# A change to a kernel

A Trainium2 kernel in raw Bass. Each change is traced through the code before it is run; then its result is given, and at the end why.

## The inputs

The reference program's inputs, by name, type and shape:

~~~text
x: float32 [2, 256, 64, 64]
L0_conv_gn_weight: float32 [256]
L0_conv_gn_bias: float32 [256]
L0_conv_qkv_weight: float32 [768, 256]
L0_conv_qkv_bias: float32 [768]
L0_conv_proj_weight: float32 [256, 256]
L0_conv_proj_bias: float32 [256]
L1_conv_gamma0: float32 [256]
L1_conv_beta0: float32 [256]
L1_conv_w0: float32 [256, 256, 3, 3]
L1_conv_gamma1: float32 [256]
L1_conv_beta1: float32 [256]
L1_conv_w1: float32 [256, 256, 3, 3]
~~~

## The kernel

This version passes the check below. Parts that the changes do not touch are left out, as marked.

~~~python
from contextlib import ExitStack
import numpy as np
import concourse.bass as bass
from concourse import mybir
ALU = mybir.AluOpType
ACT = mybir.ActivationFunctionType
F32 = mybir.dt.float32
F16 = mybir.dt.float16
AX = mybir.AxisListType
RMAX = bass.bass_isa.ReduceOp.max
P = 128
B, C, H, W = 2, 256, 64, 64
CB = C // P
HEADS = 4
HD = C // HEADS
GROUPS = 32
N = H * W
TB = 512
NB = N // TB
KT = N // P
QT = TB // P
UNITS = 2 * QT * NB
PBUF = 4
TAPS = 9
PW = W + 2
CR = 2 * TB // W
CT = CR * W
BLOCKS = H // CR
EPS = 1e-5
GN_EPS = BN_EPS = EPS
SHIFT = 32768.0
RANGE = 4096.0
GN_MAX = float(np.sqrt(C // GROUPS * N))
BN_MAX = float(np.sqrt(B * N))
GW, GB, QKVB, PB, BN0, BN1 = 0, 2, 4, 10, 12, 16
NPAR = 20
IDENT, GAVG, MASK = 0, P, 2 * P
NCONST = 2 * P + TB
POOL_TILES = {False: [kt for kt in range(KT) if kt % 4 != 3], True: [0, 1] + list(range(6, KT - 4, 3))}
DVE_TILES = {last: [kt for kt in range(KT) if kt not in POOL_TILES[last]] for last in (False, True)}
DVE_ADDS = {last: len(DVE_TILES[last]) for last in (False, True)}
POOL_ADDS = {last: len(POOL_TILES[last]) - 1 for last in (False, True)}
THREE = [kt for kt in range(16) if kt % 4 in (2, 3)]
LAST_UNIT = (UNITS - len(THREE)) // 2 - 1
ROWS_AT = LAST_UNIT + 2
def units_of(kt):
    first = 2 * kt + sum(t < kt for t in THREE)
    if kt in THREE:
        return [first], [first + 1], [first + 2]
    return ([first], [], [first + 1]) if first < UNITS else ([], [], [])
PER_BATCH = 2 * (NB - 2) + NB
NORM_PARTS = {kt: n for n, kt in enumerate((15, 17, 18, 19, 21, 22, 23, 25))}
NP = len(NORM_PARTS)
def adds_until(kt, last):
    if kt in DVE_TILES[last]:
        return DVE_TILES[last].index(kt) + 1
    return max(POOL_TILES[last].index(kt), 1)
def adds_before(adds, pair, qb):
    return pair * ((NB - 1) * adds[False] + adds[True]) + qb * adds[False]
class Shared:
    pass
def build(nc, x, qkv_t, proj_t, w0_t, w1_t, par_d, const_d, out):
    x1_d = nc.dram_tensor("x1_scratch", (B, CB, P, N), F32, kind="Internal").ap()
    with ExitStack() as top:
        def sem(name):
            return top.enter_context(nc.semaphore(name))
        def sb(stack, name, shape, dt=F32):
            return stack.enter_context(nc.sbuf_tensor(name, shape, dt))
        ps = top.enter_context(nc.psum_tensor("ps", [P, 8, TB], F32))
        ps_s = ps[:, 0:4, :].rearrange("p (s h) n -> p s h n", s=2)
        ps_max = ps[:, 4:6, :]
        ps_o = ps[:, 6, :]
        ps_misc = ps[:, 7, :]
        par = sb(top, "par", [P, NPAR])
        const = sb(top, "const", [P, NCONST])
        signs0 = sb(top, "signs0", [P, CB, TAPS, C], F16)
        wf = sb(top, "wf", [P, TAPS * C])
        wsum = sb(top, "wsum", [P, 2, CB])
        y_tile = sb(top, "y_tile", [P, 2, CB, TB])
        proj_w = sb(top, "proj_w", [P, CB, C])
        ones = sb(top, "ones", [P, P])
        gn_a = sb(top, "gn_a", [P, B * CB])
        gn_b = sb(top, "gn_b", [P, B * CB])
        bound = sb(top, "bound", [P, 4])
        fscale = sb(top, "fscale", [P, 4])
        exp_scale = sb(top, "exp_scale", [P, 1])
        qk_bias = sb(top, "qk_bias", [P, 4])
        proj_bias = sb(top, "proj_bias", [P, CB])
        bn_st = sb(top, "bn_st", [P, CB, B * NB, 6])
        xt = sb(top, "xt", [P, 2, CB, TB])
        x_used = sem("x_used")
        x_in = [sem("x_in0"), sem("x_in1")]
        y_out = [sem("y_out0"), sem("y_out1")]
        pv_done = sem("pv_done")
        proj_ready = sem("proj_ready")
        w_staged = sem("w_staged")
        wf_in, sign_done, wsum_ready = sem("wf_in"), sem("sign_done"), sem("wsum_ready")
        g = Shared()
        g.ps, g.ps_s, g.ps_max, g.ps_o, g.ps_misc, g.par, g.const = ps, ps_s, ps_max, ps_o, ps_misc, par, const
        g.signs0, g.wf, g.wsum, g.y_tile = signs0, wf, wsum, y_tile
        g.y_out, g.w_staged, g.wf_in, g.sign_done, g.wsum_ready = y_out, w_staged, wf_in, sign_done, wsum_ready
        g.proj_w, g.ones, g.gn_a, g.gn_b, g.bound, g.fscale = proj_w, ones, gn_a, gn_b, bound, fscale
        g.exp_scale, g.qk_bias, g.proj_bias, g.bn_st, g.xt = exp_scale, qk_bias, proj_bias, bn_st, xt
        g.x_used, g.x_in, g.pv_done, g.proj_ready = x_used, x_in, pv_done, proj_ready
        with ExitStack() as first:
            g.own = [slice(0, HD), slice(HD, P)]
            g.other = [slice(HD, P), slice(0, HD)]
            g.k2 = [sb(first, f"k2{h}", [P, N], F16) for h in "ab"]
            g.q2 = [sb(first, f"q2{h}", [P, N], F16) for h in "ab"]
            g.wst = sb(first, "wst", [P, CB, 3, P])
            g.y32 = sb(first, "y32", [P, 2, 2, TB])
            g.xn = sb(first, "xn", [P, 2, CB, TB])
            g.xn_in = [sem("xn_in0"), sem("xn_in1")]
            prologue(nc, x, qkv_t, proj_t, w0_t, par_d, const_d, g)
            attention(nc, x, qkv_t, w0_t, x1_d, g)
        convolutions(nc, x1_d, w1_t, out, g)
def sign_weights(nc, act, g, signs, layer, c):
    act.wait_ge(g.wf_in, 16 * (c + (layer * CB + 1)))
    nc.scalar.activation(signs[:, bass.ds(c, 1)].rearrange("p c t o -> p (c t o)"), g.wf[:],
                         ACT.Sign).then_inc(g.sign_done, 1)
    act.wait_ge(g.sign_done, c + (layer * CB + 1))
    nc.scalar.activation(g.wf[:], g.wf[:], ACT.Abs,
                         accum_out=g.wsum[:, layer, bass.ds(c, 1)]).then_inc(g.wsum_ready, 1)
def prologue(nc, x, qkv_t, proj_t, w0_t, par_d, const_d, g):
    par, const, ones = g.par, g.const, g.ones
    with ExitStack() as ctx:
        def sem(name):
            return ctx.enter_context(nc.semaphore(name))
        def sb(name, shape, dt=F32):
            return ctx.enter_context(nc.sbuf_tensor(name, shape, dt))
        xf = sb("xf", [P, B * CB, N])
        wq = sb("wq", [P, 2, CB, 3, P])
        wq_abs = sb("wq_abs", [P, 2, CB, 3, P])
        gn_st = sb("gn_st", [P, B * CB, NB, 6])
        mv = sb("mv", [P, B * CB, 2])
        mvg = sb("mvg", [P, B * CB, 2])
        dev = sb("dev", [P, B * CB])
        var = sb("var", [P, B * CB])
        std = sb("std", [P, B * CB])
        tmp = sb("tmp", [P, B * CB])
        apar = sb("apar", [P, NPAR])
        xnb = sb("xnb", [P, CB])
        cbound = sb("cbound", [P, 2, CB])
        qkb = sb("qkb", [P, 4])
        loc = sb("loc", [P, 4])
        rb = sb("rb", [P, 4])
        par_in, const_in, wq_in, proj_in = sem("par_in"), sem("const_in"), sem("wq_in"), sem("proj_in")
        xf_in = [sem(f"xf_in{i}") for i in range(B * CB)]
        small = sem("small")
        wq_abs_ready, std_ready = sem("wq_abs_ready"), sem("std_ready")
        xnb_ready, mv_ready, dev_ready, var_ready = sem("xnb_ready"), sem("mv_ready"), sem("dev_ready"), sem("var_ready")
        loc_ready, bound_ready = sem("loc_ready"), sem("bound_ready")
        pool_set = sem("pool_set")
        small_mm, gmean_mm, gdev_mm = sem("small_mm"), sem("gmean_mm"), sem("gdev_mm")
        block = ctx.enter_context(nc.Block())
        @block.sync
        def _(sp):
            for i in range(B * CB):
                sp.dma_start(xf[:, i, :], x[i // CB, i % CB]).then_inc(xf_in[i], 16)
            for s in range(2):
                sp.dma_start(g.xn[:, s], x[0, :, :, s * TB:(s + 1) * TB].rearrange("c p n -> p c n")).then_inc(
                    g.xn_in[s], 16)
            sp.dma_start(g.wst[:].rearrange("p c j o -> p (c j o)"), qkv_t[0]).then_inc(g.w_staged, 16)
            sp.dma_start(g.wf[:], w0_t[0]).then_inc(g.wf_in, 16)
        @block.scalar
        def _(act):
            act.dma_start(wq[:].rearrange("p h c j o -> p h (c j o)"),
                          qkv_t.rearrange("h p n -> p h n")).then_inc(wq_in, 16)
            act.dma_start(par[:], par_d).then_inc(par_in, 16)
            act.dma_start(g.proj_w[:], proj_t.rearrange("c p o -> p c o")).then_inc(proj_in, 16)
            act.dma_start(const[:], const_d).then_inc(const_in, 16)
            act.wait_ge(wq_in, 16)
            nc.scalar.activation(wq_abs[:], wq[:], ACT.Abs).then_inc(wq_abs_ready, 1)
            act.wait_ge(var_ready, 1)
            nc.scalar.activation(std[:], var[:], ACT.Sqrt).then_inc(std_ready, 1)
        @block.gpsimd
        def _(pool):
            nc.gpsimd.memset(ones[:], 1.0).then_inc(pool_set, 1)
            pool.wait_ge(pool_set, 1)
            for h in range(2):
                nc.gpsimd.memset(g.q2[h][g.other[h], :], 0.0).then_inc(pool_set, 1)
                nc.gpsimd.memset(g.k2[h][g.other[h], :], 0.0).then_inc(pool_set, 1)
            pool.wait_ge(pool_set, 5)
            for h in range(2):
                s0 = g.other[h].start
                nc.gpsimd.memset(g.k2[h][s0:s0 + QT, :], SHIFT).then_inc(pool_set, 1)
            pool.wait_ge(pool_set, 7)
            pool.wait_ge(loc_ready, 1)
            nc.gpsimd.partition_all_reduce(g.bound[:], loc[:], P, RMAX).then_inc(bound_ready, 1)
        @block.tensor
        def _(pe):
            mm = nc.tensor.matmul
            pe.wait_ge(wq_abs_ready, 1)
            pe.wait_ge(xnb_ready, 1)
            for j in range(2):
                for hp in range(2):
                    for c in range(CB):
                        mm(g.ps_misc[:, 2 * j + hp:2 * j + hp + 1], wq_abs[:, hp, c, j, :], xnb[:, c:c + 1],
                           start=(c == 0), stop=(c == CB - 1))
            pe.wait_ge(proj_in, 16)
            for m in range(CB):
                for c in range(CB):
                    last = mm(g.ps_misc[:, 4 + m:5 + m], g.proj_w[:, c, m * P:(m + 1) * P],
                              par[:, QKVB + 4 + c:QKVB + 5 + c], start=(c == 0), stop=(c == CB - 1))
            last.then_inc(small_mm, 1)
            pe.wait_ge(const_in, 16)
            pe.wait_ge(mv_ready, 1)
            mm(g.ps[:, 1, 0:2 * B * CB], const[:, GAVG:GAVG + P], mv[:].rearrange("p a b -> p (a b)"),
               start=True, stop=True).then_inc(gmean_mm, 1)
            pe.wait_ge(dev_ready, 1)
            mm(g.ps[:, 2, 0:B * CB], const[:, GAVG:GAVG + P], dev[:], start=True, stop=True).then_inc(gdev_mm, 1)
            pe.sem_inc(g.pv_done, 1)
            pe.sem_inc(g.proj_ready, 4)
        @block.vector
        def _(dve):
            steps = [0]
            def step(ins):
                steps[0] += 1
                ins.then_inc(small, 1)
                dve.wait_ge(small, steps[0])
            v = nc.vector
            dve.wait_ge(par_in, 16)
            step(v.scalar_tensor_tensor(out=apar[:], in0=par[:], scalar=-1.0, in1=par[:], op0=ALU.mult, op1=ALU.max))
            v.scalar_tensor_tensor(out=xnb[:], in0=apar[:, GW:GW + 2], scalar=GN_MAX, in1=apar[:, GB:GB + 2],
                                   op0=ALU.mult, op1=ALU.add).then_inc(xnb_ready, 1)
            bn = apar[:, BN0:BN0 + 8].rearrange("p (l k c) -> p l k c", l=2, k=2)
            step(v.scalar_tensor_tensor(out=cbound[:], in0=bn[:, :, 0, :], scalar=BN_MAX, in1=bn[:, :, 1, :],
                                        op0=ALU.mult, op1=ALU.add))
            def stats(i):
                dve.wait_ge(xf_in[i], 16)
                for n in range(NB):
                    last = v.bn_stats(gn_st[:, i, n, :], xf[:, i, n * TB:(n + 1) * TB])
                step(last)
                return v.bn_aggr(mv[:, i, :], gn_st[:, i].rearrange("p n s -> p (n s)"))
            for i in range(B * CB):
                last = stats(i)
            last.then_inc(mv_ready, 1)
            dve.wait_ge(small_mm, 1)
            step(v.tensor_tensor(qkb[:], g.ps_misc[:, 0:4], apar[:, QKVB:QKVB + 4], ALU.add))
            step(v.tensor_tensor(g.proj_bias[:], g.ps_misc[:, 4:6], par[:, PB:PB + 2], ALU.add))
            step(v.tensor_reduce(loc[:, 0:2], qkb[:].rearrange("p (j h) -> p j h", j=2), AX.X, ALU.max))
            v.tensor_reduce(loc[:, 2:4], cbound[:], AX.X, ALU.max).then_inc(loc_ready, 1)
            dve.wait_ge(gmean_mm, 1)
            step(v.tensor_copy(mvg[:].rearrange("p a b -> p (a b)"), g.ps[:, 1, 0:2 * B * CB]))
            step(v.tensor_tensor(tmp[:], mv[:, :, 0], mvg[:, :, 0], ALU.subtract))
            v.tensor_tensor(dev[:], tmp[:], tmp[:], ALU.mult).then_inc(dev_ready, 1)
            dve.wait_ge(bound_ready, 1)
            step(v.tensor_scalar(g.bound[:], g.bound[:], 1e-6, None, ALU.max))
            step(v.reciprocal(rb[:], g.bound[:]))
            step(v.tensor_scalar(g.fscale[:], rb[:], RANGE, None, ALU.mult))
            step(v.tensor_scalar(g.exp_scale[:], g.bound[:, 0:1], g.bound[:, 1:2], 1.0 / (RANGE * RANGE * HD ** 0.5),
                                 ALU.mult, ALU.mult))
            step(v.tensor_scalar(g.qk_bias[:, 0:2], par[:, QKVB:QKVB + 2], g.fscale[:, 0:1], None, ALU.mult))
            step(v.tensor_scalar(g.qk_bias[:, 2:4], par[:, QKVB + 2:QKVB + 4], g.fscale[:, 1:2], None, ALU.mult))
            dve.wait_ge(gdev_mm, 1)
            v.scalar_tensor_tensor(out=var[:], in0=g.ps[:, 2, 0:B * CB], scalar=GN_EPS, in1=mvg[:, :, 1],
                                   op0=ALU.add, op1=ALU.add).then_inc(var_ready, 1)
            dve.wait_ge(std_ready, 1)
            step(v.reciprocal(var[:], std[:]))
            for b in range(B):
                s = slice(b * CB, (b + 1) * CB)
                step(v.tensor_tensor(g.gn_a[:, s], var[:, s], par[:, GW:GW + 2], ALU.mult))
                step(v.tensor_tensor(tmp[:, s], mvg[:, s, 0], g.gn_a[:, s], ALU.mult))
                step(v.tensor_tensor(g.gn_b[:, s], par[:, GB:GB + 2], tmp[:, s], ALU.subtract))
            dve.sem_inc(g.x_used, 2)
def attention(nc, x, qkv_t, w0_t, x1_d, g):
    xt, y32, wst, x1t = g.xt, g.y32, g.wst, g.y_tile
    k2, q2, own, other, xn = g.k2, g.q2, g.own, g.other, g.xn
    ident = g.const[:, IDENT:IDENT + P]
    mask = g.const[0:QT, MASK:MASK + TB].rearrange("p (a n) -> p a n", a=QT)
    with ExitStack() as ctx:
        def sem(name):
            return ctx.enter_context(nc.semaphore(name))
        def sb(name, shape, dt=F32):
            return ctx.enter_context(nc.sbuf_tensor(name, shape, dt))
        k1 = [sb(f"k1{h}", [P, N], F16) for h in "ab"]
        q1 = [sb(f"q1{h}", [P, N], F16) for h in "ab"]
        vals = sb("vals", [P, KT, P])
        prob = sb("prob", [P, PBUF, 2 * TB])
        acc_dve = sb("acc_dve", [P, 2 * TB])
        acc_pool = sb("acc_pool", [P, 2 * TB])
        tot = sb("tot", [P, 2 * TB])
        o_raw = sb("o_raw", [P, TB])
        rec = sb("rec", [P, TB])
        o_all = sb("o_all", [P, CB, N])
        pair_bias = sb("pair_bias", [P, 2])
        pair_gn = sb("pair_gn", [P, 2, CB])
        m_part = sb("m_part", [P, UNITS])
        m_max = sb("m_max", [P, 2 * QT])
        m_neg = sb("m_neg", [P, 2 * QT])
        ps_v = [g.ps_o, g.ps_misc]
        xn_ready = sem("xn_ready")
        xn_begun = sem("xn_begun")
        y_ready = sem("y_ready")
        hi_ready = sem("hi_ready")
        qhi_copied = sem("qhi_copied")
        qlo_done, klo_done = sem("qlo_done"), sem("klo_done")
        v_copied = sem("v_copied")
        s_ready = sem("s_ready")
        exp_done = sem("exp_done")
        dve_add, pool_add = sem("dve_add"), sem("pool_add")
        tot_ready = sem("tot_ready")
        sum_ready = sem("sum_ready")
        o_copied = sem("o_copied")
        rec_done = sem("rec_done")
        norm_done = sem("norm_done")
        mx_ready, mx_used = sem("mx_ready"), sem("mx_used")
        m_max_done = sem("m_max_done")
        m_neg_ready = sem("m_neg_ready")
        m_rows = sem("m_rows")
        q2_ready = sem("q2_ready")
        out_ready = sem("out_ready")
        x1_ready = sem("x1_ready")
        bias_ready = sem("bias_ready")
        x1_used = sem("x1_used")
        block = ctx.enter_context(nc.Block())
        def cols(i, n=TB):
            return bass.ds(i * n, n)
        @block.sync
        def _(sp):
            def load(src, b, n, s, used):
                sp.wait_ge(g.x_used, used)
                sp.dma_start(xt[:, s], src[b, :, :, cols(n)].rearrange("c p n -> p c n")).then_inc(g.x_in[s], 16)
            def store(b, n, s):
                sp.wait_ge(x1_ready, (b * NB + n + 3) * CB)
                sp.dma_start(x1_d[b, :, :, cols(n)].rearrange("c p n -> p c n"), x1t[:, s]).then_inc(g.y_out[s], 16)
            for b in range(B):
                before = b * PER_BATCH
                for hp in range(2):
                    pair = b * 2 + hp
                    with sp.Fori(1, NB // 2) as n2:
                        for s in range(2):
                            load(x, b, n2 * 2 + s, s, n2 * 2 + (before + hp * (NB - 2) + s - 1))
                    if pair < B * 2 - 1:
                        sp.wait_ge(g.proj_ready, 4 + (pair + 1) * (3 * NB))
                        sp.dma_start(wst[:].rearrange("p c j o -> p (c j o)"),
                                     qkv_t[1 - hp]).then_inc(g.w_staged, 16)
                        for s in range(2):
                            sp.dma_start(xn[:, s], x[(pair + 1) // 2, :, :, s * TB:(s + 1) * TB].rearrange(
                                "c p n -> p c n")).then_inc(g.xn_in[s], 16)
                before += 2 * (NB - 2)
                for s in range(2):
                    load(x, b, s, s, 1 + s + before)
                with sp.Fori(1, NB // 2) as n2:
                    for s in range(2):
                        load(x, b, n2 * 2 + s, s, n2 * 2 + (before + 1 + s))
                        store(b, (n2 - 1) * 2 + s, s)
                if b < B - 1:
                    sp.wait_ge(g.wsum_ready, b + 1)
                    sp.dma_start(g.wf[:], w0_t[b + 1]).then_inc(g.wf_in, 16)
                for s in range(2):
                    store(b, NB - 2 + s, s)
        @block.gpsimd
        def _(pool):
            def split(b, hp, n2, s):
                pn = (b * 2 + hp) * NB + n2 * 2 + s
                pool.wait_ge(g.pv_done, 1 + (b * 2 + hp) * (NB * KT))
                pool.wait_ge(hi_ready, pn * 2 + 1)
                for h in range(2):
                    nc.gpsimd.tensor_tensor(q2[h][own[h], cols(n2 * 2 + s)], y32[own[h], s, 0],
                                            q1[h][own[h], cols(n2 * 2 + s)], ALU.subtract).then_inc(qlo_done, 1)
            def split_k(b, hp, n2, s):
                pn = (b * 2 + hp) * NB + n2 * 2 + s
                pool.wait_ge(hi_ready, pn * 2 + 2)
                for h in range(2):
                    nc.gpsimd.tensor_tensor(k1[h][own[h], cols(n2 * 2 + s)], y32[own[h], s, 1],
                                            k2[h][own[h], cols(n2 * 2 + s)], ALU.subtract).then_inc(klo_done, 1)
            def normalize_input(b, hp, n2, s):
                pn = (b * 2 + hp) * NB + n2 * 2 + s
                pool.wait_ge(g.x_in[s], b * (8 * PER_BATCH) + hp * (8 * (NB - 2)) + n2 * 16)
                pool.wait_ge(g.proj_ready, 1 + pn * 3)
                pool.wait_ge(qlo_done, 2 + 2 * pn)
                pool.wait_ge(klo_done, 2 * pn)
                pool.sem_inc(xn_begun, 1)
                for c in range(CB):
                    nc.gpsimd.tensor_scalar(xn[:, s, c], xt[:, s, c], pair_gn[:, 0, c:c + 1], pair_gn[:, 1, c:c + 1],
# ... lines 377 to 418 left out
        def _(act):
            def project(b, hp, n2, s):
                pn = (b * 2 + hp) * NB + n2 * 2 + s
                for j in range(2):
                    act.wait_ge(g.proj_ready, 4 + pn * 3 + j + 1)
                    act.wait_ge(klo_done if j else qlo_done, 2 + 2 * pn)
                    nc.scalar.activation(y32[:, s, j], g.ps_s[:, s, j], ACT.Identity,
                                         bias=pair_bias[:, j:j + 1],
                                         scale=g.fscale[:, j:j + 1]).then_inc(y_ready, 1)
                    act.wait_ge(y_ready, 4 + pn * 2 + (j + 1))
                    for h in range(2):
                        for dst in ((k2[h][own[h]], k1[h][other[h]]) if j else (q1[h][own[h]],)):
                            last = nc.scalar.activation(dst[:, cols(n2 * 2 + s)], y32[own[h], s, j], ACT.Copy)
                    last.then_inc(hi_ready, 1)
            def softmax(pair, qb, first, last=False):
                it = pair * NB + qb
                for kt in range(KT):
                    act.wait_ge(s_ready, it * KT + (kt + 1))
                    if kt >= PBUF or not first:
                        act.wait_ge(g.pv_done, 1 + it * KT + (kt - PBUF + 1))
                        old, of_last = (kt - PBUF) % KT, last and kt >= PBUF
                        adder, adds = (dve_add, DVE_ADDS) if old in DVE_TILES[of_last] else (pool_add, POOL_ADDS)
                        n = adds_until(old, of_last) - (0 if kt >= PBUF else adds[False])
                        act.wait_ge(adder, adds_before(adds, pair, qb) + n)
                    nc.scalar.activation(prob[:, kt % PBUF], g.ps_s[:, kt % 2].rearrange("p h n -> p (h n)"),
                                         ACT.Exp, scale=g.exp_scale[:]).then_inc(exp_done, 1)
                    if kt == 0 and not first:
                        copy_output(it)
                if last:
                    copy_output(it + 1)
            def copy_output(blocks):
                act.wait_ge(g.pv_done, 1 + blocks * KT)
                act.wait_ge(norm_done, blocks * NP)
                nc.scalar.activation(o_raw[:], g.ps_o, ACT.Copy).then_inc(o_copied, 1)
            act.sem_inc(o_copied, 1)
            act.sem_inc(y_ready, 4)
            with act.Fori(0, B) as b:
                with act.Fori(0, 2) as hp:
                    it0 = (b * 2 + hp) * NB
                    for j, gn in enumerate((g.gn_a, g.gn_b)):
                        nc.scalar.activation(pair_gn[:, j], gn[:, bass.ds(b * CB, CB)], ACT.Copy)
                    for j in range(2):
                        last = nc.scalar.activation(pair_bias[:, j:j + 1], g.qk_bias[:, bass.ds(hp + 2 * j, 1)], ACT.Copy)
                    last.then_inc(bias_ready, 1)
                    act.wait_ge(bias_ready, b * 2 + hp + 1)
                    for s in range(2):
                        act.wait_ge(g.xn_in[s], 16 * (b * 2 + hp + 1))
                        for c in range(CB):
                            nc.scalar.activation(xn[:, s, c], xn[:, s, c], ACT.Identity, bias=pair_gn[:, 1, c:c + 1],
                                                 scale=pair_gn[:, 0, c:c + 1]).then_inc(xn_ready, 1)
                    act.wait_ge(g.pv_done, 1 + it0 * KT)
                    with act.Fori(0, NB // 2) as n2:
                        for s in range(2):
                            project(b, hp, n2, s)
                    softmax(b * 2 + hp, 0, True)
                    with act.Fori(1, NB - 1) as qb:
                        softmax(b * 2 + hp, qb, False)
                    softmax(b * 2 + hp, NB - 1, False, True)
                sign_weights(nc, act, g, g.signs0, 0, b)
# ... lines 478 to 507 left out
            def first_maxima(it, n2, s, units):
                if units[0] == 0:
                    pe.wait_ge(qhi_copied, 2 * (it + n2 * 2 + s + 1))
                    pe.wait_ge(klo_done, 2 * (it + n2 * 2 + s + 3))
                for n in units:
                    h, t = n // QT, n % QT
                    pe.wait_ge(mx_used, 1 + it * UNITS + (n2 * 2 + s) * (2 * QT) + n)
                    mm(g.ps_max[:, n % 2], q1[h][:, t * P:(t + 1) * P], k1[h][:, cols(n2 * 2 + s)],
                       start=True, stop=True).then_inc(mx_ready, 1)
            def next_maxima(it, qb, units):
                for u in units:
                    h, t, kb = u // (QT * NB), u // NB % QT, u % NB
                    pe.wait_ge(mx_used, 1 + it * UNITS + u)
                    mm(g.ps_max[:, u % 2], q1[h][:, bass.ds(qb * TB + t * P, P)], k1[h][:, kb * TB:(kb + 1) * TB],
                       start=True, stop=True).then_inc(mx_ready, 1)
            def max_rows(it):
                pe.wait_ge(m_neg_ready, it + 1)
                for h in range(2):
                    last = mm(g.ps_misc[0:QT, h * P:(h + 1) * P], m_neg[:, h * QT:(h + 1) * QT], ident,
                              start=True, stop=True)
                last.then_inc(m_rows, 1)
            def column_sums(pair, qb, last):
                if last:
                    pe.wait_ge(pool_add, adds_before(POOL_ADDS, pair, qb) + POOL_ADDS[True])
                    pe.wait_ge(dve_add, adds_before(DVE_ADDS, pair, qb) + DVE_ADDS[True])
                else:
                    pe.wait_ge(tot_ready, pair * (NB - 1) + qb + 2)
                parts = [acc_pool, acc_dve] if last else [tot]
                for part in parts:
                    for h in range(2):
                        ins = mm(g.ps_misc[own[h], :], g.ones[:, 0:HD], part[:, h * TB:(h + 1) * TB],
                                 start=(part is parts[0]), stop=(part is parts[-1]))
                ins.then_inc(sum_ready, 1)
            def values(tiles, kt):
                pe.wait_ge(exp_done, tiles)
                for h in range(2):
                    last = mm(g.ps_o[own[h], :], vals[:, kt, own[h]], prob[:, kt % PBUF, h * TB:(h + 1) * TB],
                              start=(kt == 0), stop=(kt == KT - 1))
                last.then_inc(g.pv_done, 1)
# ... lines 547 to 574 left out
            def output_projection(b, n2, s, later):
                pe.wait_ge(norm_done, b * (2 * NB * NP) + (2 * NB - later + 1) * NP)
                pe.wait_ge(x1_ready, (b * NB + n2 * 2 + s + 1) * CB)
                for m in range(CB):
                    for c in range(CB):
                        last = mm(g.ps_s[:, s, m], g.proj_w[:, c, m * P:(m + 1) * P],
                                  o_all[:, c, cols(n2 * 2 + s)], start=(c == 0), stop=(c == CB - 1))
                last.then_inc(out_ready, 1)
# ... lines 583 to 617 left out
            def split_q(b, hp, n2, s):
                pn = (b * 2 + hp) * NB + n2 * 2 + s
                here = cols(n2 * 2 + s)
                dve.wait_ge(g.pv_done, 1 + (b * 2 + hp) * (NB * KT))
                dve.wait_ge(hi_ready, pn * 2 + 1)
                for h in range(2):
                    v.tensor_copy(q1[h][other[h], here], q1[h][own[h], here]).then_inc(qhi_copied, 1)
            def copy_v(b, hp, n2, s):
                pn = (b * 2 + hp) * NB + n2 * 2 + s
                dve.wait_ge(g.proj_ready, 4 + (pn + 1) * 3)
                v.tensor_copy(vals[:, bass.ds((n2 * 2 + s) * QT, QT), :],
                              ps_v[s].rearrange("p (t d) -> p t d", t=QT)).then_inc(v_copied, 1)
            def first_maxima(it, n2, s, units):
                for n in units:
                    dve.wait_ge(mx_ready, it * UNITS + (n2 * 2 + s) * (2 * QT) + (n + 1))
                    v.tensor_reduce(m_part[:, bass.ds(n2 * 2 + (n * NB + s), 1)], g.ps_max[:, n % 2], AX.X,
                                    ALU.max).then_inc(mx_used, 1)
            def project_step(b, hp, n2, s):
                it0 = (b * 2 + hp) * NB
                before = (n2 - 1 + s, 1 - s)
                first_maxima(it0, n2 - 1, s, [0])
                copy_v(b, hp, *before)
                first_maxima(it0, n2 - 1, s, [1])
                split_q(b, hp, *before)
                first_maxima(it0, n2 - 1, s, [2])
                first_maxima(it0, n2 - 1, s, [3, 4, 5, 6, 7])
            def next_maxima(it, units):
                for u in units:
                    dve.wait_ge(mx_ready, it * UNITS + (u + 1))
                    v.tensor_reduce(m_part[:, u:u + 1], g.ps_max[:, u % 2], AX.X, ALU.max).then_inc(mx_used, 1)
            def negate_max(it):
                dve.wait_ge(mx_used, 2 + it * UNITS + UNITS)
                v.tensor_reduce(m_max[:], m_part[:].rearrange("p (t k) -> p t k", k=NB), AX.X,
                                ALU.max).then_inc(m_max_done, 1)
                dve.wait_ge(m_max_done, it + 1)
                v.tensor_scalar(m_neg[:], m_max[:], -1.0 / SHIFT, None, ALU.mult).then_inc(m_neg_ready, 1)
            def write_max_rows(it, qb):
                dve.wait_ge(m_rows, it + 1)
                for h in range(2):
                    s0 = other[h].start
                    v.tensor_tensor(q2[h][s0:s0 + QT, cols(qb)].rearrange("p (a n) -> p a n", a=QT),
                                    g.ps_misc[0:QT, h * P:(h + 1) * P].unsqueeze(1).to_broadcast([QT, QT, P]),
                                    mask, ALU.mult).then_inc(q2_ready, 1)
            def normalize(it, hp, qb, part, parts):
                size = TB // parts
                c = slice(part * size, (part + 1) * size)
                if part == 0:
                    dve.wait_ge(sum_ready, it + 2)
                    dve.wait_ge(o_copied, it + 2)
                v.reciprocal(rec[:, c], g.ps_misc[:, c]).then_inc(rec_done, NP // parts)
                dve.wait_ge(rec_done, it * NP + (part + 1) * (NP // parts))
                v.tensor_tensor(o_all[:, bass.ds(hp, 1), bass.ds(qb * TB + part * size, size)].rearrange(
                    "p a n -> p (a n)"), o_raw[:, c], rec[:, c], ALU.mult).then_inc(norm_done, NP // parts)
# ... lines 671 to 693 left out
            def residual(b, n2, s):
                nn = b * NB + n2 * 2 + s
                dve.wait_ge(out_ready, nn + 1)
                dve.wait_ge(g.x_in[s], b * (8 * PER_BATCH) + 16 * (NB - 2) + (n2 + 1) * 16)
                dve.wait_ge(g.y_out[s], 16 * (b * (NB // 2) + n2 + 1))
                dve.wait_ge(x1_used, (nn + 1) * CB)
                for m in range(CB):
                    v.scalar_tensor_tensor(out=x1t[:, s, m], in0=g.ps_s[:, s, m],
                                           scalar=g.proj_bias[:, m:m + 1], in1=xt[:, s, m],
                                           op0=ALU.add, op1=ALU.add).then_inc(x1_ready, 1)
                dve.wait_ge(x1_ready, (nn + 3) * CB)
                dve.sem_inc(g.x_used, 1)
            def statistics(b, n2, s):
                nn = b * NB + n2 * 2 + s
                for m in range(CB):
                    v.bn_stats(g.bn_st[:, m, bass.ds(nn, 1), :].rearrange("p a s -> p (a s)"),
                               x1t[:, s, m]).then_inc(x1_used, 1)
# ... lines 711 to 739 left out
def convolutions(nc, x1_d, w1_t, out, g):
    with ExitStack() as ctx:
        def sem(name):
            return ctx.enter_context(nc.semaphore(name))
        def sb(name, shape, dt=F32):
            return ctx.enter_context(nc.sbuf_tensor(name, shape, dt))
# ... lines 746 to 765 left out
        small = sem("bn_small")
# ... lines 767 to 782 left out
        def where(k):
            b, q = k // BLOCKS % B, k % BLOCKS
            return b, q, max(q * CR - 1, 0), min((q + 1) * CR + 1, H)
        def slot_rows(k):
            b, q, first, end = where(k)
            return slice(first - (q * CR - 1), end - (q * CR - 1))
        @block.sync
        def _(sp):
            def load_rows(k):
                b, q, first, end = where(k)
                if k >= 2:
                    sp.wait_ge(comb_done, (k - 1) * CB * 4)
                for c in range(CB):
                    sp.dma_start(rows[:, k % 2, c, slot_rows(k), :].rearrange("p r w -> p (r w)"),
                                 x1_d[b, c, :, first * W:end * W]).then_inc(rows_in[k % 2][c], 16)
            def load_weights(c):
                sp.wait_ge(g.wsum_ready, CB + c)
                sp.dma_start(g.wf[:], w1_t[c]).then_inc(g.wf_in, 16)
            def load_residual(k):
                b, q, _, _ = where(k)
                sp.dma_start(res[k % 2], x1_d[b, :, :, q * CT:(q + 1) * CT].rearrange("c p n -> p c n")).then_inc(
                    res_in[k % 2], 16)
            for b in range(B):
                for s in range(2):
                    sp.wait_ge(g.y_out[s], 16 + 16 * (b + 1) * NB // 2)
                for q in range(BLOCKS):
                    load_rows(b * BLOCKS + q)
                    if q == 1:
                        load_weights(b)
            for k in range(2):
                load_residual(k)
            for k in range(B * BLOCKS):
                b, q, _, _ = where(k)
                sp.wait_ge(res_done, (k + 1) * CB)
                sp.dma_start(out[b, :, :, q * CT:(q + 1) * CT].rearrange("c p n -> p c n"), res[k % 2]).then_inc(
                    res_out[k % 2], 16)
                if k + 2 < B * BLOCKS:
                    sp.wait_ge(res_out[k % 2], 16 * (k // 2 + 1))
                    load_residual(k + 2)
            for s in range(2):
                sp.wait_ge(res_out[s], 16 * B * BLOCKS // 2)
        @block.gpsimd
        def _(pool):
            edges = parts[:].rearrange("p s c h k r w -> p (s c h k r) w")
            nc.gpsimd.memset(edges[:, :, 0:1], 0.0).then_inc(border, 1)
            nc.gpsimd.memset(edges[:, :, PW - 1:PW], 0.0).then_inc(border, 1)
            for l in range(2):
                for c in range(CB):
                    pool.wait_ge(g.sign_done, l * CB + c + 1)
                    g0, g1, g2 = (signs[l][:, c, 3 * i:3 * (i + 1), :] for i in range(3))
                    plus, minus = wmid[:, l, c, 0], wmid[:, l, c, 1]
                    base = (l * CB + c) * 3
                    nc.gpsimd.tensor_tensor(minus, g0, g2, ALU.add).then_inc(wmid_step, 1)
                    pool.wait_ge(wmid_step, base + 1)
                    nc.gpsimd.tensor_tensor(plus, minus, g1, ALU.add).then_inc(wmid_step, 1)
                    pool.wait_ge(wmid_step, base + 2)
                    nc.gpsimd.tensor_tensor(minus, minus, g1, ALU.subtract).then_inc(wmid_step, 1)
            for k in range(B * BLOCKS):
                b, q, _, _ = where(k)
                pool.wait_ge(res_in[k % 2], 16 * (k // 2 + 1))
                for m in range(CB):
                    pool.wait_ge(conv_evac, CB + (B * BLOCKS + k) * CB + m + 1)
                    nc.gpsimd.tensor_tensor(res[k % 2][:, m], res[k % 2][:, m], hid[:, m, b, q * CT:(q + 1) * CT],
                                            ALU.add).then_inc(res_done, 1)
        @block.scalar
        def _(act):
            def relu(l, k, blocks=range(CB)):
                b, q, first, end = where(k)
                dst = rows[:, k % 2, :, slot_rows(k), :]
                for c in blocks:
                    if l == 0:
                        act.wait_ge(rows_in[k % 2][c], 16 * (k // 2 + 1))
                    else:
                        act.wait_ge(comb_done, (k - 1) * CB * 4)
                    src = dst[:, c] if l == 0 else hid[:, c, b, first * W:end * W].rearrange("p (r w) -> p r w", w=W)
                    nc.scalar.activation(dst[:, c], src, ACT.Relu, bias=bn_b[:, l, c:c + 1],
                                         scale=bn_a[:, l, c:c + 1]).then_inc(relu_done, 1)
            def split_hi(k, blocks=range(CB)):
                if k >= 2:
                    act.wait_ge(conv_ready, (k - 1) * CB)
                for c in blocks:
                    for pos in range(4):
                        act.wait_ge(comb_done, (k * CB + c) * 4 + pos + 1)
                        nc.scalar.activation(parts[:, k % 2, c, 0, pos, :, 1:W + 1], comb[:, c, pos],
                                             ACT.Copy).then_inc(hi_done, 1)
            def half(l, k):
                for m in range(CB):
                    act.wait_ge(conv_ready, k * CB + m + 1)
                    act.wait_ge(mid_done, k * CB + m + 1)
                    nc.scalar.activation(half1[:, m], g.ps[:, 4 * m + 1, :], ACT.Copy,
                                         scale=cs[:, l, 1:2]).then_inc(half_done, 1)
            for l in range(2):
                act.wait_ge(bvar_ready, l + 1)
                nc.scalar.activation(bstd[:], bvar[:], ACT.Sqrt).then_inc(bstd_ready, 1)
                act.wait_ge(bn_ready, l + 1)
                k0, k1 = l * B * BLOCKS, (l + 1) * B * BLOCKS
                for c in range(CB):
                    relu(l, k0, [c])
                    split_hi(k0, [c])
                for k in range(k0, k1 + 1):
                    if k0 < k < k1:
                        split_hi(k)
                    if k + 1 < k1:
                        relu(l, k + 1)
                    if k == k0:
                        act.wait_ge(scale_ready, l + 1)
                    else:
                        half(l, k - 1)
                    if l == 0 and k % BLOCKS == 2:
                        sign_weights(nc, act, g, signs1, 1, k // BLOCKS)
        @block.tensor
        def _(pe):
            def weights(l, c, pos, dx):
                if pos in (1, 2):
                    return wmid[:, l, c, pos - 1, dx]
                return signs[l][:, c, (0 if pos == 0 else 6) + dx]
            def products(l, k2, s):
                k = k2 * 2 + s + l * B * BLOCKS
                for m in range(CB):
                    pe.wait_ge(conv_evac, k * CB + (m + 1))
                    if m:
                        pe.wait_ge(scale_ready, l + 1)
                    for c in range(CB):
                        pe.wait_ge(wmid_step, (l * CB + c + 1) * 3)
                        for pos in range(4):
                            pe.wait_ge(lo_done, k * (CB * 4) + (c * 4 + pos + 1))
                            for dx in range(3):
                                for h in range(2):
                                    last = nc.tensor.matmul(
                                        g.ps[:, 4 * m + pos, :], weights(l, c, pos, dx)[:, m * P:(m + 1) * P],
                                        parts[:, s, c, h, pos, :, dx:dx + W],
                                        start=(c + dx + h == 0), stop=(c == CB - 1 and dx == 2 and h == 1))
                    last.then_inc(conv_ready, 1)
            pe.sem_inc(conv_evac, CB)
            for l in range(2):
                pe.wait_ge(g.wsum_ready, (l + 1) * CB)
                pe.wait_ge(conv_evac, CB + l * B * BLOCKS * CB)
                for c in range(CB):
                    last = nc.tensor.matmul(g.ps[:, 7, 0:1], g.ones[:], g.wsum[:, l, c:c + 1],
                                            start=(c == 0), stop=(c == CB - 1))
                last.then_inc(wsum_mm, 1)
                if l == 0:
                    pe.wait_ge(border, 2)
                with pe.Fori(0, B * BLOCKS // 2) as k2:
                    for s in range(2):
                        products(l, k2, s)
        @block.vector
        def _(dve):
            v = nc.vector
            steps = [0]
            def step(ins):
                steps[0] += 1
                ins.then_inc(small, 1)
                dve.wait_ge(small, steps[0])
            def batch_norm(l):
                par, col = g.par, (BN0, BN1)[l]
                for m in range(CB):
                    step(v.bn_aggr(bmv[:, m, :], g.bn_st[:, m].rearrange("p n s -> p (n s)")))
                v.tensor_scalar(bvar[:], bmv[:, :, 1], BN_EPS, None, ALU.add).then_inc(bvar_ready, 1)
                dve.wait_ge(bstd_ready, l + 1)
                step(v.reciprocal(brs[:], bstd[:]))
                step(v.tensor_tensor(btmp[:], brs[:], par[:, col:col + 2], ALU.mult))
                step(v.tensor_scalar(bn_a[:, l, :], btmp[:], g.fscale[:, 2 + l:3 + l], None, ALU.mult))
                step(v.tensor_tensor(brs[:], bmv[:, :, 0], btmp[:], ALU.mult))
                step(v.tensor_tensor(btmp[:], par[:, col + 2:col + 4], brs[:], ALU.subtract))
                v.tensor_scalar(bn_b[:, l, :], btmp[:], g.fscale[:, 2 + l:3 + l], None, ALU.mult).then_inc(bn_ready, 1)
            def layer_scale(l):
                dve.wait_ge(wsum_mm, l + 1)
                step(v.tensor_scalar(wmean[:], g.ps[:, 7, 0:1], 1.0 / (C * C * TAPS * RANGE), None, ALU.mult))
                step(v.tensor_tensor(cs[:, l, 0:1], wmean[:], g.bound[:, 2 + l:3 + l], ALU.mult))
                for i, f in ((1, 0.5), (2, -0.5), (3, -1.0)):
                    last = v.tensor_scalar(cs[:, l, i:i + 1], cs[:, l, 0:1], f, None, ALU.mult)
                last.then_inc(scale_ready, 1)
                dve.wait_ge(scale_ready, l + 1)
            def lo_part(k, c, pos):
                dve.wait_ge(hi_done, (k * CB + c) * 4 + pos + 1)
                hi, lo = (parts[:, k % 2, c, h, pos, :, 1:W + 1] for h in range(2))
                v.tensor_tensor(lo, comb[:, c, pos], hi, ALU.subtract).then_inc(lo_done, 1)
# ... lines 961 to 1019 left out
def constants():
    c = np.zeros((P, NCONST), np.float32)
    c[:, IDENT:IDENT + P] = np.eye(P)
    size = C // GROUPS
    c[:, GAVG:GAVG + P] = np.kron(np.eye(P // size), np.ones((size, size))) / size
    for t in range(QT):
        c[t, MASK + t * P:MASK + (t + 1) * P] = 1.0
    return c
def columns(*vectors):
    return np.ascontiguousarray(np.concatenate([np.asarray(v).reshape(-1, P) for v in vectors]).T)
def kernel(**inputs):
# ... lines 1031 to 1033 left out
    arrays = {
# ... lines 1035 to 1039 left out
        "w1_t": np.ascontiguousarray(a["L1_conv_w1"].transpose(1, 2, 3, 0).reshape(CB, P, TAPS * C)),
        "par": columns(a["L0_conv_gn_weight"], a["L0_conv_gn_bias"], a["L0_conv_qkv_bias"], a["L0_conv_proj_bias"],
                       a["L1_conv_gamma0"], a["L1_conv_beta0"], a["L1_conv_gamma1"], a["L1_conv_beta1"]),
        "const": constants(),
    }
    nc = bacc.Bacc("TRN2", target_bir_lowering=False, num_devices=1)
    args = [nc.dram_tensor(f"in_{k}", v.shape, F32, kind="ExternalInput").ap() for k, v in arrays.items()]
    args.append(nc.dram_tensor("out_y", (B, CB, P, N), F32, kind="ExternalOutput").ap())
# ... lines 1048 to 1051 left out
~~~

## The check

Each version is built for the chip and then run in the instruction-level simulator with its race detector on. The run must end, and the outputs must be finite and agree with the reference within bounds. A version can fail by a data race, a semaphore race, a deadlock, NaN or inf, wrong values, a read of memory that it has not written, or a refusal by the build. The simulator fills memory that was never written with NaN and refuses most reads of bytes that still belong to an earlier tile. The race detector takes semaphore waits and drains, with what follows from them, as order. Queue order serves between TensorE's matmuls and transposes, except in the row-tile case below; on another engine it does not order a compute instruction's write after an earlier compute instruction's read, whatever the distance. It also counts as data races, when nothing orders them, two engines on one PSUM bank and 32-partition quadrant, reads included; two matmuls from different row tiles of one tiling mode into one bank and quadrant; and two Pool instructions in which different Q7 cores both read or both write the same 16 partitions, the cores being counted from each operand's start partition. A wait on an engine's compute instruction covers its earlier compute instructions. Most reads of SBUF or PSUM bytes last written under another tensor's name are refused, padding included.

## Change 1, to the kernel above

~~~diff
--- before.py
+++ after.py
@@ -138,6 +138,7 @@
         var = sb("var", [P, B * CB])
         std = sb("std", [P, B * CB])
         tmp = sb("tmp", [P, B * CB])
+        spare = sb("spare", [P, B * CB])
         apar = sb("apar", [P, NPAR])
         xnb = sb("xnb", [P, CB])
         cbound = sb("cbound", [P, 2, CB])
@@ -164,15 +165,16 @@
             sp.dma_start(g.wf[:], w0_t[0]).then_inc(g.wf_in, 16)
         @block.scalar
         def _(act):
+            act.dma_start(par[:], par_d).then_inc(par_in, 16)
             act.dma_start(wq[:].rearrange("p h c j o -> p h (c j o)"),
                           qkv_t.rearrange("h p n -> p h n")).then_inc(wq_in, 16)
-            act.dma_start(par[:], par_d).then_inc(par_in, 16)
             act.dma_start(g.proj_w[:], proj_t.rearrange("c p o -> p c o")).then_inc(proj_in, 16)
             act.dma_start(const[:], const_d).then_inc(const_in, 16)
             act.wait_ge(wq_in, 16)
             nc.scalar.activation(wq_abs[:], wq[:], ACT.Abs).then_inc(wq_abs_ready, 1)
             act.wait_ge(var_ready, 1)
             nc.scalar.activation(std[:], var[:], ACT.Sqrt).then_inc(std_ready, 1)
+            nc.scalar.activation(spare[:], var[:], ACT.Exp)
         @block.gpsimd
         def _(pool):
             nc.gpsimd.memset(ones[:], 1.0).then_inc(pool_set, 1)
~~~

### Trace

1. The diff, hunk by hunk.
 - Hunk 1 adds `spare = sb("spare", [P, B * CB])` to the prologue: [128, 4] fp32, 16 bytes per partition.
 - Hunk 2a moves `act.dma_start(par[:], par_d).then_inc(par_in, 16)` ahead of the `wq` load on the ACT queue.
 - Hunk 2b adds `nc.scalar.activation(spare[:], var[:], ACT.Exp)` as the last ACT instruction of the prologue block. It reads `var`, writes `spare`, and increments nothing.

2. Space for `spare`. It grows the prologue by 16 bytes per partition beside `xf`, which holds 4 * 4096 * 4 = 65536 bytes. The growth is small, so it likely fits. `var` after `spare` in the list changes nothing else by name; later prologue buffers only move by at most one small slot.

3. Does the swapped DMA order break a wait? `par_in` receives only the `par` load, and DVE waits `dve.wait_ge(par_in, 16)`. `wq_in` receives only the `wq` load, and ACT waits `act.wait_ge(wq_in, 16)` before the Abs. Each semaphore has a single DMA of 16, so the full count means that DMA's own data has landed. Destinations `par` and `wq` are disjoint. PE reads `par` columns only after `xnb_ready`, which DVE raises after its `par_in` wait. The swap closes on those waits.

4. Is the new activation legal? Source and destination are SBUF fp32 [128, 4] at matching shapes. Exp with no bias is the form `softmax` already uses. Sqrt and Exp may sit in different table sets, which the Trainium skill's ScalarE page describes as a cost of about 2.7 µs, with the load placed by the back end. No fault there.

5. Is `var` written before Exp reads it? DVE writes it with `v.scalar_tensor_tensor(out=var[:], ...).then_inc(var_ready, 1)`, and ACT has `act.wait_ge(var_ready, 1)` ahead of both activations. The read after write is ordered. The value is a group variance plus 1e-5, of moderate size for ordinary input, so Exp stays finite.

6. Who writes `var` next, and is that write held until Exp has read it? The DVE tail reads:
 `dve.wait_ge(std_ready, 1)`
 `step(v.reciprocal(var[:], std[:]))`
 The reciprocal writes all four columns of `var` on all 128 partitions. ACT's order is Sqrt(`std` from `var`) with `.then_inc(std_ready, 1)`, then Exp(`spare` from `var`) with no increment.
 By values: `var_ready` = 1 releases ACT; Sqrt completes and `std_ready` goes 0 to 1; DVE's wait is met at once, while Exp has yet to run or is running. DVE then issues the reciprocal into the same 16 bytes per partition.

7. Can anything else order them? A wait on an engine's compute instruction covers its earlier compute instructions, and Exp is later than Sqrt, so `std_ready` >= 1 says nothing of Exp. Between the wait and the reciprocal DVE executes no other wait. `small` is incremented by DVE's own steps. `wq_abs_ready` belongs to an ACT instruction two before Exp. The block's end lies after both accesses and orders neither against the other. In the opposite direction, Exp has no wait on `small` or any DVE semaphore following the reciprocal, so the write does not come before the read by order either. The read of `var` by Exp and its overwrite by the reciprocal are unordered.

8. Before the change the only ACT reader of `var` was Sqrt, whose completion is exactly what `std_ready` reports. That increment was sufficient for Sqrt, the one reader then, and does not cover Exp, which comes after it.

9. Does the `spare` write conflict with another access? No other prologue instruction names `spare`. Its bytes may be taken by an `attention` buffer once the prologue's stack closes, but the `nc.Block()` was entered last on that stack and so exits before the buffers are released. The printed lines do not show what its exit emits; the same dependence covers `std`. This remains secondary.

10. Deadlock and values. No wait was added and no increment removed, so counts are unchanged. `gn_a` and `gn_b` derive from the reciprocal of `std`, which Exp does not touch, so outputs would stay correct whichever way the race falls.

11. Weighing. The single fault is the write after read on `var`: ACT Exp against DVE `v.reciprocal(var[:], std[:])`. It lacks an order on every schedule and lies in straight-line code that executes once, so the race detector should report it in the prologue before the attention phase. The forecast is a data race.

Verdict before the run: it fails with a data race (chance of passing: 4 in 100).

### Result

The version failed with a data race.

~~~text
RaceCondition: Single-core race (core 0)
WRITE(var) without proper synchronization with prior op READ(var) which is Activation instruction #7, but this WRITE is only synchronized with Activation instructions through #6.
Prior Instruction I-70 : ACT Activation out=[dt.float32@spare_set:[[4, 128], [1, 4]]] in=[dt.float32@var_set:[[4, 128], [1, 4]], 0, 1, 0] func=ActivationFunctionType.Exp 
Current Instruction I-191 : DVE Reciprocal wait:S[std_ready]>=1 out=[dt.float32@var_set:[[4, 128], [1, 4]]] in=[dt.float32@std_set:[[4, 128], [1, 4]]]  update:S[small]++1
~~~

## Trying a fix

Step 6 found it: ACT instruction #7, I-70, is the Exp that reads var; DVE's Reciprocal I-191 writes var after std_ready>=1, which covers ACT only through #6, the Sqrt. The repair tried here has std_ready report Exp, so the increment moves there.

~~~diff
--- before.py
+++ after.py
@@ -174,6 +174,6 @@
             nc.scalar.activation(wq_abs[:], wq[:], ACT.Abs).then_inc(wq_abs_ready, 1)
             act.wait_ge(var_ready, 1)
-            nc.scalar.activation(std[:], var[:], ACT.Sqrt).then_inc(std_ready, 1)
-            nc.scalar.activation(spare[:], var[:], ACT.Exp)
+            nc.scalar.activation(std[:], var[:], ACT.Sqrt)
+            nc.scalar.activation(spare[:], var[:], ACT.Exp).then_inc(std_ready, 1)
         @block.gpsimd
         def _(pool):
~~~

With the increment on Exp, the wait for std_ready covers Exp's read of var and the earlier Sqrt's write of std. The count stays 1, and Exp waits on nothing that DVE does later, so no deadlock arises. No space is added. The swapped loads keep their own semaphores, and nothing reads spare. A second fault behind the first is the small remaining risk. Chance of passing: 96 in 100.

The patched version passed the check.

The run confirms that `std_ready`, raised by the Exp, orders both ACT reads of `var` before the reciprocal; the patched version was not run on a chip. This cures the fault and keeps every part of the change. It gives up the overlap of the Exp with the reciprocal, an overlap that was itself the race. Placing the Exp before the Sqrt, with the increment left on the Sqrt, should also serve by the same rule (not run). The swapped loads were not tested alone.

## Why change 1 failed

The deciding rule is the check's: a wait on an engine's compute instruction covers its earlier compute instructions, not a later one. In the passing kernel the Sqrt was the last ACT reader of `var`, so the same wait sufficed.

On a chip the missing order is real, since the Trainium skill's architecture page says engines run in parallel and synchronize only through semaphores. The harm stops at `spare`, however: the Exp could read an overwritten `var`, but no printed line reads `spare`, and the reciprocal takes `std`. So outputs would likely stay right (not run).

The trace in hindsight. Steps 6 and 7 decided it, and step 8 correctly names what protected the old code.

Step 2 is false where it says "`var` after `spare` in the list": `var`, `std` and `tmp` are declared before `spare`, and only `apar` and later buffers follow it. The verdict does not rest on that.

Step 9 leaves the block's exit open, and the failing report does not settle it. The patched version keeps `spare` and its write, and the check raised nothing there. DVE now also waits for that write through `std_ready`, so the pass clears the patched version in the simulator without showing what the exit alone orders.

To carry over. When an instruction that reads a buffer is added after the one whose semaphore releases that buffer's next writer on another engine, check that the writer's wait, or some other order ahead of the write, also covers the new reader, even if the new result is never used.
